# A change to a kernel

A Trainium2 kernel in raw Bass. Each change is traced through the code before it is run; then its result is given, and at the end why.

## The inputs

From the reference program:

~~~python
kernel_name = 'mk_vit_tower_d2_tok_img768_r4_787efd'
~~~

The reference program's inputs, by name, type and shape:

~~~text
x: float32 [64, 64, 64, 3]
L0_tok_W: float32 [768, 192]
L0_tok_b: float32 [192]
L0_tok_pos_emb: float32 [16, 192]
L0_attn_W_qkv: float32 [192, 576]
L0_attn_b_qkv: float32 [576]
L0_ffn_phi: float32 [4, 256, 192]
L0_ffn_w1: float32 [4, 192, 768]
L0_ffn_b1: float32 [4, 768]
L0_ffn_w2: float32 [4, 768, 192]
L0_ffn_b2: float32 [4, 192]
L1_attn_qA: float32 [192, 48]
L1_attn_qB: float32 [48, 192]
L1_attn_kA: float32 [192, 48]
L1_attn_kB: float32 [48, 192]
L1_attn_vA: float32 [192, 48]
L1_attn_vB: float32 [48, 192]
L1_attn_o_w: float32 [192, 192]
L1_ffn_Wg: float32 [192, 4]
L1_ffn_bg: float32 [4]
L1_ffn_Wge: float32 [4, 192, 8]
L1_ffn_bge: float32 [4, 8]
L1_ffn_W1: float32 [32, 192, 768]
L1_ffn_b1: float32 [32, 768]
L1_ffn_W2: float32 [32, 768, 192]
L1_ffn_b2: float32 [32, 192]
~~~

## The kernel

This version passes the check below. Parts that the changes do not touch are left out, as marked.

~~~python
import numpy as np
import concourse.bass as bass
from concourse import mybir
from contextlib import ExitStack
F32 = mybir.dt.float32
BF16 = mybir.dt.bfloat16
U32 = mybir.dt.uint32
I32 = mybir.dt.int32
ACT = mybir.ActivationFunctionType
ALU = mybir.AluOpType
AX = mybir.AxisListType
P = 128
IMAGES, PATCHES, D = 64, 16, 192
TOKENS = IMAGES * PATCHES
TILES = TOKENS // P
TILE_IMAGES = P // PATCHES
KD, NKD = 96, 2
PATCH_CHUNKS = 768 // P
EPS = 1e-5
BIG = float(2.0 ** 100)
SLOT_E, SLOTS, HID = 4, 256, 768
ALL_SLOTS = SLOT_E * SLOTS
SLOT_CHUNKS = ALL_SLOTS // P
HC = HID // P
HALF = HID // 2
# ... lines 26 to 31 stand in the diff
MOE_TILES = (TOPK * TOKENS + EXPERTS * (P - 1)) // P
LANE_BITS = 7
class Chain:
    def __init__(self, eng, sem, base=0, turn=None):
        self.eng, self.sem, self.base, self.n, self.turn = eng, sem, base, 0, turn
    def after(self, ins):
        self.n += 1
        ins.then_inc(self.sem, 1)
        self.eng.wait_ge(self.sem, self.base + self.n)
        if self.turn is not None:
            self.eng.sem_inc(self.turn, 1)
class Scope(ExitStack):
    ended = []
    def __init__(self, nc, stage):
        super().__init__()
        self.nc, self.stage = nc, stage
    def sb(self, name, shape, dt=F32):
        return self.enter_context(self.nc.sbuf_tensor(f"{self.stage}_{name}", shape, dt))
    def ps(self, name, shape, dt=F32):
        return self.enter_context(self.nc.psum_tensor(f"{self.stage}_{name}", shape, dt))
    def sem(self, name):
        sem = self.nc.alloc_semaphore(f"{self.stage}_{name}")
        Scope.ended.append(sem)
        return sem
    @staticmethod
    def retire(nc):
        nc.clear_and_free_semaphores(Scope.ended)
        nc.all_engine_barrier()
        Scope.ended = []
    def block(self):
        return self.enter_context(self.nc.Block())
def keep_busy(pe, g, bank, products):
    for _ in range(products):
        pe.matmul(bank[:, 0:P], g.ident[:], g.ident[:], start=True, stop=True)
def embed(nc, g, xT, tokW, pos_rows, tok_b_rows):
    with Scope(nc, "emb") as s:
        x_sb = s.sb("x", [P, PATCH_CHUNKS, TOKENS])
        w_sb = s.sb("w", [P, PATCH_CHUNKS, D])
        pos = s.sb("pos", [P, D])
        tokb = s.sb("tokb", [P, D])
        acc = [s.ps(f"acc{i}", [P, 512]) for i in range(TILES)]
        w_in = [s.sem(f"w_in{j}") for j in range(PATCH_CHUNKS)]
        rows_in, bias_ready, acc_ready, h_done = (s.sem(n) for n in ("rows_in", "bias_ready", "acc_ready", "h_done"))
        block = s.block()
        @block.sync
        def _(sp):
            for j in range(PATCH_CHUNKS):
                sp.dma_start(w_sb[:, j, :], tokW[:, j, :]).then_inc(w_in[j], 16)
                sp.dma_start(x_sb[:, j, :], xT[:, j, :]).then_inc(w_in[j], 16)
            sp.dma_start(g.phi[:], g.d_phi).then_inc(g.phi_in, 16)
            sp.dma_start(g.w1[:], g.d_w1).then_inc(g.w1_in, 16)
            sp.dma_start(g.w2[:], g.d_w2).then_inc(g.w2_in, 16)
        @block.scalar
        def _(act):
            act.dma_start(g.ident[:], g.d_ident).then_inc(g.ident_in, 16)
            act.dma_start(pos[:], pos_rows).then_inc(rows_in, 16)
            act.dma_start(tokb[:], tok_b_rows).then_inc(rows_in, 16)
        @block.tensor
        def _(pe):
            pe.wait_ge(g.ident_in, 16)
            keep_busy(pe, g, acc[-1], 6)
            for j in range(PATCH_CHUNKS):
                pe.wait_ge(w_in[j], 32)
                for i in range(TILES):
                    mm = pe.matmul(acc[i][:, 0:D], x_sb[:, j, i * P:(i + 1) * P], w_sb[:, j, :],
                                   start=(j == 0), stop=(j == PATCH_CHUNKS - 1))
                    if j == PATCH_CHUNKS - 1:
                        mm.then_inc(acc_ready, 1)
        @block.vector
        def _(dve):
            dve.wait_ge(rows_in, 32)
            dve.tensor_tensor(pos[:], pos[:], tokb[:], ALU.add).then_inc(bias_ready, 1)
            dve.wait_ge(bias_ready, 1)
            for i in range(TILES):
                dve.wait_ge(acc_ready, i + 1)
                dve.tensor_tensor(g.h[:, i, :], acc[i][:, 0:D], pos[:], ALU.add).then_inc(h_done, 1)
            dve.wait_ge(h_done, TILES)
def layernorm(nc, g, stage, banks=None, loads=(), loaded=None):
    with Scope(nc, stage) as s:
# ... lines 111 to 114 left out
        stats_ready, mv_ready, step, var_ready, sd_ready, xn_ready, t_ready, xnT_done = (
# ... lines 116 to 142 left out
        def _(pe):
            pe.wait_ge(g.ident_in, 16)
            keep_busy(pe, g, psT[-1], 16)
            for i in range(TILES):
                pe.wait_ge(xn_ready, i + 1)
                for k in range(NKD):
                    at = (i % 2 * NKD + k) * P
                    tr = pe.transpose(psT[i // 2][0:KD, at:at + P], g.xn[:, i, k * KD:(k + 1) * KD], g.ident[:])
                tr.then_inc(t_ready, 1)
        @block.scalar
        def _(act):
            act.wait_ge(var_ready, 1)
            act.activation(sd[:], ve[:], ACT.Sqrt).then_inc(sd_ready, 1)
            for j in range(TILES // 2):
                act.wait_ge(t_ready, 2 * j + 2)
                for k in range(NKD):
                    src = psT[j][0:KD, :].rearrange("p (i k c) -> p i k c", i=2, k=NKD)[:, :, k, :]
                    dst = g.xnT[:, k, 2 * j * P:(2 * j + 2) * P].rearrange("p (i c) -> p i c", i=2)
                    act.activation(dst, src, ACT.Copy).then_inc(xnT_done, 1)
HEADS_U = 6
KEYS_DEEP = 3
class Attend:
# ... lines 165 to 181 left out
    def scores(self, pe, u, operands):
# ... lines 183 to 186 left out
        for b in range(2):
            q, k = operands(u, b)
            mm = pe.matmul(self.sc[u % 2][:, b, 0:3 * P], q, k, start=True, stop=True)
        mm.then_inc(self.sc_ready, 1)
    def transposes(self, pe, u):
# ... lines 192 to 194 left out
        for hd in range(HEADS_U):
            tr = pe.transpose(self.pt[hd // 4][:, (hd % 4) * P:(hd % 4 + 1) * P], self.prob[:, u % 2, hd, :], self.g.ident[:])
# ... lines 197 to 238 left out
def attention0(nc, g, a):
    DH, GH = 16, 6
# ... lines 241 to 248 left out
        w_in, qk_ready, qk_done, v_ready, v_done, step = (
            s.sem(n) for n in ("w_in", "qk_ready", "qk_done", "v_ready", "v_done", "step"))
# ... lines 251 to 332 left out
            def finish(u):
                i, grp = u // 2, u % 2
                hs = g.h[:, i, grp * 96:(grp + 1) * 96]
                dve.wait_ge(t.av_ready, u + 1)
                dve.tensor_tensor(o[:, u % 2, :].rearrange("p (h d) -> p h d", h=GH),
                                  t.av[u % 2][:, 0:GH * DH].rearrange("p (h d) -> p h d", h=GH),
                                  t.rinv[:, u % 2, :].unsqueeze(2).to_broadcast([P, GH, DH]), ALU.mult).then_inc(t.av_done, 1)
                dve.wait_ge(t.av_done, u + 1)
                c.after(dve.tensor_tensor(hs, hs, o[:, u % 2, :], ALU.add))
# ... lines 342 to 353 left out
def attention1(nc, g, a):
    DH, GH, RANK = 32, 3, 48
# ... lines 356 to 358 left out
    with Scope(nc, "at1") as s:
# ... lines 360 to 368 left out
        w_in, rot_ready, low_ready, low_done, qk_ready, cs_done, rope_done, v_ready, v_done, oT_ready, o_ready, prob_ready, step = (
            s.sem(n) for n in ("w_in", "rot_ready", "low_ready", "low_done", "qk_ready", "cs_done", "rope_done", "v_ready",
                               "v_done", "oT_ready", "o_ready", "prob_ready", "step"))
# ... lines 372 to 385 left out
        parts = [(x, grp, half) for x in range(2) for grp in range(2) for half in range(2)]
# ... lines 387 to 470 left out
        def _(dve):
            c = Chain(dve, step)
            dve.wait_ge(w_in, 16 * len(loads))
            for x in range(2):
                src = wb[:, x, :].rearrange("p (h r d) -> p h r d", h=HEADS_U, r=2)
                dst = wr[:, x, :].rearrange("p (h r d) -> p h r d", h=HEADS_U, r=2)
                dve.tensor_scalar(dst[:, :, 0, :], src[:, :, 1, :], -1.0, None, ALU.mult).then_inc(rot_ready, 1)
                dve.tensor_copy(dst[:, :, 1, :], src[:, :, 0, :]).then_inc(rot_ready, 1)
            for n, (x, grp, half) in enumerate(parts):
                dst = (t.qT[0:KD] if x == 0 else t.kT[:])[:, grp, half * 512:(half + 1) * 512]
# ... lines 481 to 487 left out
            def finish(u):
                dve.wait_ge(o_ready, u + 1)
                dve.tensor_tensor(g.h[:, u, :], g.h[:, u, :], t.av[u % 2][:, 256:256 + D], ALU.add).then_inc(t.av_done, 1)
# ... lines 491 to 509 left out
def slot_weights(nc, g, CT, Dn, zn):
    with Scope(nc, "slw") as s:
# ... lines 512 to 520 left out
            s.sem(n) for n in ("step", "cl_ready", "lg_ready", "cmax_ready", "cexp_ready", "rz_ready", "cw_ready", "tp_ready",
                               "ct_done", "dl_ready", "dsub_ready", "dexp_ready", "dsum_ready", "dn_done"))
        block = s.block()
        def chunks(bank):
# ... lines 525 to 532 left out
        def _(pe):
            pe.wait_ge(g.phi_in, 16)
            def transposed(bank, src, ready):
                for c in range(SLOT_CHUNKS):
                    tr = pe.transpose(chunks(bank)[:, c, :], src[:, c * P:(c + 1) * P], g.ident[:])
                tr.then_inc(ready, 1)
            def logits(i):
                if i >= 2:
                    pe.wait_ge(lg_ready, i - 1)
                for half in range(2):
                    for k in range(NKD):
                        mm = pe.matmul(cl[:, i % 2, half, :], g.xnT[:, k, i * P:(i + 1) * P],
# ... lines 545 to 548 left out
            for i in range(TILES + 1):
# ... lines 550 to 554 left out
                if i >= 1:
                    pe.wait_ge(cw_ready, i)
# ... lines 557 to 562 left out
        def _(act):
            def leave(i):
                act.wait_ge(cl_ready, i + 1)
                if i >= 2:
                    act.wait_ge(dl_ready, i - 1)
                    act.wait_ge(cmax_ready, i - 1)
                act.activation(lg[:, i % 2, :].rearrange("p (a c) -> p a c", a=2), cl[:, i % 2], ACT.Copy).then_inc(lg_ready, 1)
            leave(0)
            for i in range(TILES + 1):
# ... lines 572 to 581 left out
                if i < TILES:
                    act.wait_ge(rz_ready, i + 1)
                    act.activation(ex[:, b, :], ex[:, b, :], ACT.Copy, scale=rz[:, b:b + 1]).then_inc(cw_ready, 1)
                if i >= 1:
                    act.wait_ge(tp_ready, i)
                    act.activation(tile(CT, i - 1), chunks(tp), ACT.Copy).then_inc(ct_done, 1)
                if i < TILES:
                    act.wait_ge(dsub_ready, i + 1)
                    act.activation(tile(Dn, i), tile(Dn, i), ACT.Exp).then_inc(dexp_ready, 1)
        @block.vector
        def _(dve):
# ... lines 593 to 603 left out
            for i in range(TILES):
# ... lines 605 to 609 left out
                dve.wait_ge(cexp_ready, SLOT_E * (i + 1))
                c.after(dve.tensor_reduce(zsum[:, b:b + 1], ze[:, b, :], AX.X, ALU.add))
                dve.reciprocal(rz[:, b:b + 1], zsum[:, b:b + 1]).then_inc(rz_ready, 1)
                if i + 1 < TILES:
                    maximum(i + 1)
                dve.wait_ge(rz_ready, i + 1)
                c.after(dve.tensor_scalar(zn[:, i, :], ze[:, b, :], rz[:, b:b + 1], None, ALU.mult))
                if i >= 1:
                    sums(i - 1)
            sums(TILES - 1)
        @block.gpsimd
        def _(pool):
            for i in range(TILES):
# ... lines 623 to 633 stand in the diff
        b_in, step, g_ready, one, rest1, two, three, b_done, g_out = (
# ... lines 635 to 650 stand in the diff
        @block.tensor
        def _(pe):
            pe.wait_ge(g.w1_in, 16)
# ... lines 654 to 680 stand in the diff
        @block.vector
        def _(dve):
            c = Chain(dve, step)
            dve.wait_ge(b_in, 16)
            c.after(dve.tensor_copy(bp[:, 0, :], b1f[:, 0, :]))
            c.after(dve.tensor_tensor(b1f[:, 1, :], b1f[:, 0, :], bp[:, 0, :], ALU.subtract))
            c.after(dve.tensor_copy(bp[:, 1, :], b1f[:, 1, :]))
            dve.tensor_tensor(bp[:, 2, :], b1f[:, 1, :], bp[:, 1, :], ALU.subtract).then_inc(b_done, 1)
# ... lines 689 to 900 stand in the diff
                                                  zn[:, bass.ds(t, 1), e:e + 1].rearrange("p o e -> p (o e)"),
                                                  acc[:], ALU.mult, ALU.add)
# ... lines 903 to 940 stand in the diff
    SETS = TILES * G1 + TILES
    LOWEST = float(np.finfo(np.float32).min)
    with Scope(nc, "rte") as s:
        wg = s.sb("wg", [KD, NKD, G1 + EXPERTS])
        bg = s.sb("bg", [P, G1 + EXPERTS])
        tri, ones = s.sb("tri", [P, P]), s.sb("ones", [P, P])
        tri32 = s.sb("tri32", [P, EXPERTS, EXPERTS])
        steps = s.sb("steps", [P, TILES])
        lane, tile_lane = s.sb("lane", [P, P]), s.sb("tile_lane", [P, MOE_TILES])
# ... lines 950 to 965 left out
        part = s.sb("part", [P, 2, 2, TILES, G1])
        gate = s.sb("gate", [P, 2, 2, TILES])
        both = s.sb("both", [P, SETS, E1])
# ... lines 969 to 972 left out
        cnt, need, base, incl = (s.sb(n, [P, EXPERTS]) for n in ("cnt", "need", "base", "incl"))
# ... lines 974 to 976 left out
        val_ready, mask_ready, tile_ready, row_in_ready = (s.sem(n) for n in ("val_ready", "mask_ready", "tile_ready", "row_in_ready"))
        quarter = TILES * TOPK // 4
        c_in, lg_ready, ones_ready, diff_ready, exp_ready, sel_ready, pos_ready, in_ready, step = (
            s.sem(n) for n in ("c_in", "lg_ready", "ones_ready", "diff_ready", "exp_ready", "sel_ready", "pos_ready",
                               "in_ready", "step"))
        xn_out, row_ready, owner_ready, owner_out, slot_done = (
            s.sem(n) for n in ("xn_out", "row_ready", "owner_ready", "owner_out", "slot_done"))
# ... lines 984 to 990 left out
        def _(sp):
            sp.dma_start(xn_dram.rearrange("(i p) d -> p i d", p=P), g.xn[:]).then_inc(xn_out, 16)
            sp.wait_ge(xn_out, 16)
# ... lines 994 to 1002 left out
        def _(pe):
            pe.wait_ge(c_in, 16 * len(loads))
            for i in range(TILES):
                for k in range(NKD):
                    mm = pe.matmul(ps_lg[:, i * 36:(i + 1) * 36], g.xnT[:, k, i * P:(i + 1) * P], wg[:, k, :],
                                   start=(k == 0), stop=(k == NKD - 1))
            mm.then_inc(lg_ready, 1)
# ... lines 1010 to 1013 left out
            pe.matmul(ps_cnt[:, 0:EXPERTS], ones[:], cum[:, TILES, :], start=True, stop=True).then_inc(pos_ready, 1)
            pe.wait_ge(owner_ready, 1)
            pe.matmul(ps_cnt[0:1, P:P + MOE_TILES], owner[:], g.ident[:, 0:MOE_TILES], start=True, stop=True).then_inc(owner_out, 1)
            for n in range(TILES * TOPK):
# ... lines 1018 to 1020 left out
                mm = pe.matmul(ps_row[:, 0:2 * MOE_TILES], in_lane[:, n, :], row_in[:, n].rearrange("p a t -> p (a t)"), start=(n == 0), stop=(n == TILES * TOPK - 1))
# ... lines 1022 to 1027 left out
        def _(dve):
# ... lines 1029 to 1098 left out
            for n in range(0, TILES * TOPK, quarter):
                at = slice(n, n + quarter)
# ... lines 1101 to 1114 left out
def expert_tiles(nc, g, a, rt, xn_dram, y_dram):
    DEEP = 3
    ROUNDS = MOE_TILES // DEEP
    with Scope(nc, "ext") as s:
        w1 = s.sb("w1", [KD + 1, DEEP, NKD, HID])
        w2 = s.sb("w2", [P, DEEP, HC, D])
        b2 = s.sb("b2", [P, DEEP, D])
        x = s.sb("x", [P, DEEP, D])
        xT = s.sb("xT", [KD + 1, DEEP, NKD, P])
        H = s.sb("H", [P, DEEP, HC, P])
        y = s.sb("y", [P, DEEP, D])
        xi, yi = ([s.sb(f"{n}{i}", [P, 1], U32) for i in range(DEEP)] for n in ("xi", "yi"))
        hp = [s.ps(f"hp{i}", [P, 2, 512]) for i in range(DEEP)]
        xp, yp = s.ps("xp", [P, 512]), s.ps("yp", [P, 512])
        xi_ready, yi_ready, xp_ready, xT_done, hid_ready, gelu_done, y_ready, y_done, consts, turn = (
            s.sem(n) for n in ("xi_ready", "yi_ready", "xp_ready", "xT_done", "hid_ready", "gelu_done", "y_ready",
                               "y_done", "consts", "turn"))
        w1_in, w2_in, x_in, y_out = ([s.sem(f"{n}{i}") for i in range(DEEP)] for n in ("w1_in", "w2_in", "x_in", "y_out"))
        block = s.block()
        def program(eng, tile):
            for p in range(DEEP):
                tile(p, p, 0, True, False)
            with eng.Fori(1, ROUNDS - 1) as r:
                for p in range(DEEP):
                    tile(DEEP * r + p, p, r, False, False)
            for p in range(DEEP):
                tile(DEEP * (ROUNDS - 1) + p, p, ROUNDS - 1, False, True)
# ... lines 1142 to 1155 left out
        def _(pe):
            pe.wait_ge(consts, 1)
            def transpose_x(t, p, r):
# ... lines 1159 to 1161 left out
                for k in range(NKD):
                    tr = pe.transpose(xp[0:KD, k * P:(k + 1) * P], x[:, p, k * KD:(k + 1) * KD], g.ident[:])
                tr.then_inc(xp_ready, 1)
            def up(t, p, r, first):
# ... lines 1166 to 1169 left out
                for c in range(HC):
                    for k in range(NKD):
                        rows = KD + k
                        mm = pe.matmul(hp[p][:, c // 3, (c % 3) * P:(c % 3 + 1) * P], w1[0:rows, p, k, c * P:(c + 1) * P],
                                       xT[0:rows, p, k, :], start=(k == 0), stop=(k == NKD - 1))
                mm.then_inc(hid_ready, 1)
            def down(t, p, r):
                pe.wait_ge(w2_in[p], 32 * r + 32)
                pe.wait_ge(gelu_done, t + 1)
                if not isinstance(t, int) or t > 0:
                    pe.wait_ge(y_done, t)
                for c in range(HC):
                    mm = pe.matmul(yp[:, 0:D], H[:, p, c, :], w2[:, p, c, :], start=(c == 0), stop=(c == HC - 1))
                mm.then_inc(y_ready, 1)
# ... lines 1184 to 1233 left out
        def _(pool):
            def gather(t, p):
                pool.wait_ge(xi_ready, t + 1)
                pool.sem_inc(turn, 1)
                pool.indirect_dma_start(out=x[:, p, :], out_offset=None, in_=xn_dram,
                                        in_offset=bass.IndirectOffsetOnAxis(ap=xi[p][:], axis=0)).then_inc(x_in[p], 16)
            def scatter(t, p, r, first):
                pool.wait_ge(yi_ready, t + 1)
                pool.wait_ge(y_done, t + 1)
                if not first:
                    pool.wait_ge(y_out[(p - 1) % DEEP], 16 * (r + (p - 1) // DEEP) + 16)
                pool.sem_inc(turn, 1)
# ... lines 1246 to 1259 left out
            pool.wait_ge(turn, 2 * MOE_TILES)
def combine(nc, g, rt, y_dram, out):
    with Scope(nc, "cmb") as s:
        rows = s.sb("rows", [P, TILES, TOPK, D])
        row_in = [s.sem(f"row_in{i}") for i in range(TILES)]
        h_step = [s.sem(f"h_step{i}") for i in range(TILES)]
        by_choice = y_dram[0:TOPK * TOKENS].rearrange("(k i p) d -> i p k d", k=TOPK, i=TILES)
        block = s.block()
        def load(eng, i):
            eng.dma_start(rows[:, i], by_choice[i]).then_inc(row_in[i], 16)
# ... lines 1270 to 1274 left out
        def _(dve):
            for i in range(0, TILES, 2):
                dve.wait_ge(row_in[i], 16)
                dve.wait_ge(row_in[i + 1], 16)
                for k in range(TOPK):
                    for j in (i, i + 1):
                        if k > 0:
                            dve.wait_ge(h_step[j], k)
                        dve.scalar_tensor_tensor(g.h[:, j, :], rows[:, j, k, :], rt.gate[:, j, k:k + 1], g.h[:, j, :],
                                                 ALU.mult, ALU.add).then_inc(h_step[j], 1)
        @block.sync
        def _(sp):
            for i in range(0, TILES, 2):
                load(sp, i)
            for i in range(TILES):
                sp.wait_ge(h_step[i], TOPK)
                sp.dma_start(out[i * P:(i + 1) * P, :], g.h[:, i, :]).then_inc(g.out_done, 16)
            sp.wait_ge(g.out_done, 16 * TILES)
def routed_moe(nc, g, a, out):
    with Scope(nc, "rmoe") as s:
# ... lines 1295 to 1298 left out
        xn_dram = nc.dram_tensor("xn", (TOKENS, D), F32).ap()
        y_dram = nc.dram_tensor("y_by_choice", (TOPK * TOKENS + P, D), F32).ap()
        route(nc, g, a, rt, xn_dram)
        expert_tiles(nc, g, a, rt, xn_dram, y_dram)
        combine(nc, g, rt, y_dram, out)
def build(nc, a, out):
    Scope.ended = []
    with Scope(nc, "vit") as s:
        g = Globals()
        g.h = s.sb("h", [P, TILES, D])
# ... lines 1309 to 1324 stand in the diff
def layouts(x, L0_tok_W, L0_tok_b, L0_tok_pos_emb, L0_attn_W_qkv, L0_attn_b_qkv, L0_ffn_phi, L0_ffn_w1, L0_ffn_b1,
            L0_ffn_w2, L0_ffn_b2, L1_attn_qA, L1_attn_qB, L1_attn_kA, L1_attn_kB, L1_attn_vA, L1_attn_vB, L1_attn_o_w,
            L1_ffn_Wg, L1_ffn_bg, L1_ffn_Wge, L1_ffn_bge, L1_ffn_W1, L1_ffn_b1, L1_ffn_W2, L1_ffn_b2):
    c = np.ascontiguousarray
    kd = lambda w: c(np.asarray(w).reshape(NKD, KD, -1).transpose(1, 0, 2))
    rows = lambda v: c(np.broadcast_to(np.asarray(v).reshape(1, -1), (P, np.asarray(v).size)))
    x = np.asarray(x)
    patches = x.reshape(IMAGES, 4, 16, 4, 16, 3).transpose(0, 1, 3, 2, 4, 5).reshape(TOKENS, 768)
    a = {}
    a["xT"] = c(patches.T.reshape(PATCH_CHUNKS, P, TOKENS).transpose(1, 0, 2))
    a["tokW"] = c(np.asarray(L0_tok_W).reshape(PATCH_CHUNKS, P, D).transpose(1, 0, 2))
    a["pos_rows"] = c(np.tile(np.asarray(L0_tok_pos_emb), (TILE_IMAGES, 1)))
    a["tok_b_rows"] = rows(L0_tok_b)
    a["ident"] = np.eye(P, dtype=np.float32)
    a["wqkv"] = kd(L0_attn_W_qkv)
    bq = np.asarray(L0_attn_b_qkv)
    a["bqk"] = c(bq[0:2 * D].reshape(4, KD).T)
    a["bv_rows"] = rows(bq[2 * D:])
    p = np.arange(KD)
    a["head_mask0"] = (p[:, None] // 16 == np.arange(6)[None, :]).astype(np.float32)
    a["head_mask1"] = (p[:, None] // 32 == np.arange(3)[None, :]).astype(np.float32)
    q = np.arange(P)
    a["mask_q"] = c(np.tile(np.concatenate([
        (q[None, :] // PATCHES == np.arange(8)[:, None]), (q[None, :] % PATCHES == np.arange(16)[:, None])
    ]).astype(np.float32), (1, TILES)))
    mk = np.concatenate([(q[None, :] // PATCHES != np.arange(8)[:, None]),
                         (q[None, :] % PATCHES > np.arange(16)[:, None])]).astype(np.float32) * np.float32(-BIG)
    a["mask_k"] = c(np.broadcast_to(mk[:, None, :], (24, 6, P)))
# ... lines 1353 to 1359 stand in the diff
    both[:, :rank], both[:, 64:] = np.asarray(L1_attn_qA), np.asarray(L1_attn_kA)
    a["qkA"] = kd(both)
    a["qkB"] = np.zeros((64 + rank, 2, D), np.float32)
    a["qkB"][:rank, 0], a["qkB"][64:, 1] = np.asarray(L1_attn_qB), np.asarray(L1_attn_kB)
    a["vA"], a["vB"] = kd(L1_attn_vA), c(np.asarray(L1_attn_vB))
    a["o_w"] = kd(L1_attn_o_w)
    hd = 32
    inv = np.float32(1.0) / np.float32(10000.0) ** (np.arange(0, hd, 2, dtype=np.float32) / np.float32(hd))
    fr = np.outer(np.arange(PATCHES, dtype=np.float32), inv).astype(np.float32)
    emb = np.concatenate([fr, fr], -1)
    table = lambda f: c(np.tile(f(emb).astype(np.float32).T, (3, 512 // PATCHES)))
    a["cosT"], a["sinT"] = table(np.cos), table(np.sin)
    a["wgate"] = kd(np.concatenate([np.asarray(L1_ffn_Wg), np.asarray(L1_ffn_Wge).transpose(1, 0, 2).reshape(D, EXPERTS)], 1))
    a["bgate_rows"] = rows(np.concatenate([np.asarray(L1_ffn_bg), np.asarray(L1_ffn_bge).reshape(-1)]))
# ... lines 1374 to 1399 left out
~~~

## The check

Each version is built for the chip and then run in the instruction-level simulator with its race detector on. The run must end, and the outputs must be finite and agree with the reference within bounds. A version can fail by a data race, a semaphore race, a deadlock, NaN or inf, wrong values, a read of memory that it has not written, or a refusal by the build. The simulator fills memory that was never written with NaN and refuses most reads of bytes that still belong to an earlier tile. The race detector takes semaphore waits and drains, with what follows from them, as order. Queue order serves between TensorE's matmuls and transposes, except in the row-tile case below; on another engine it does not order a compute instruction's write after an earlier compute instruction's read, whatever the distance. It also counts as data races, when nothing orders them, two engines on one PSUM bank and 32-partition quadrant, reads included; two matmuls from different row tiles of one tiling mode into one bank and quadrant; and two Pool instructions in which different Q7 cores both read or both write the same 16 partitions, the cores being counted from each operand's start partition. A wait on an engine's compute instruction covers its earlier compute instructions. Most reads of SBUF or PSUM bytes last written under another tensor's name are refused, padding included.

## Change 1, to the kernel above

~~~diff
--- before.py
+++ after.py
@@ -26,6 +26,8 @@
 PAIRS = ((0, 0), (0, 1), (0, 2), (1, 0), (1, 1), (2, 0))
 PROWS = len(PAIRS) * PATCHES
 BROWS = PROWS + 3
+G_PIECES, D_PIECES = tuple(k for k, _ in PAIRS), tuple(k for _, k in PAIRS)
+G_STORED = 16 * (2 * 3 + len(PAIRS))
 G1, E1 = 4, 8
 EXPERTS = G1 * E1
 TOPK = 4
@@ -623,11 +625,12 @@
                 pool.wait_ge(dsum_ready, i + 1)
                 pool.tensor_tensor(by_image(tile(Dn, i)), by_image(tile(Dn, i)), spread(dsum[:, i % 2]), ALU.mult).then_inc(dn_done, 1)
             pool.wait_ge(dn_done, TILES)
-def hidden_pieces(nc, g, b1, g_dram, b_dram):
+def hidden_pieces(nc, g, Dn, b1, g_dram, d_dram, b_dram):
     WIDE = SLOT_E * HID
+    ALL = WIDE + ALL_SLOTS
     with Scope(nc, "hid") as s:
-        gp = s.sb("gp", [P, 2, 3, WIDE], BF16)
-        rest = s.sb("rest", [P, 2, HID])
+        gp = s.sb("gp", [P, 2, 3, ALL], BF16)
+        rest = s.sb("rest", [P, 2, ALL_SLOTS])
         b1f = s.sb("b1f", [P, 2, WIDE // P])
         bp = s.sb("bp", [P, 3, WIDE // P], BF16)
         gps = [s.ps(f"gps{i}", [P, 2, 512]) for i in range(4)]
@@ -635,16 +638,23 @@
             s.sem(n) for n in ("b_in", "step", "g_ready", "one", "rest1", "two", "three", "b_done", "g_out"))
         out_done = g.g_out
         block = s.block()
-        steps = [(i, e) for i in range(TILES) for e in range(SLOT_E)]
+        STEPS = SLOT_E + 1
+        steps = [(i, e) for i in range(TILES) for e in range(STEPS)]
+        def half_of(e):
+            return 512 if e == 0 else HALF
         @block.sync
         def _(sp):
             sp.dma_start(b1f[:, 0, :], b1).then_inc(b_in, 16)
             sp.wait_ge(b_done, 1)
             sp.dma_start(b_dram.rearrange("k (p c) -> p k c", p=P), bp[:]).then_inc(g_out, 16)
             for i in range(TILES):
+                sp.wait_ge(three, STEPS * i + 1)
+                for row, k in enumerate(D_PIECES):
+                    dst = d_dram[i * TILE_IMAGES:(i + 1) * TILE_IMAGES, row * PATCHES:(row + 1) * PATCHES, :]
+                    sp.dma_start(dst, gp[:, i % 2, k, WIDE:]).then_inc(out_done[i % 2], 16)
                 for half in range(2):
                     at = slice(half * WIDE // 2, (half + 1) * WIDE // 2)
-                    sp.wait_ge(three, SLOT_E * i + 2 * half + 2)
+                    sp.wait_ge(three, STEPS * i + 2 * half + 3)
                     for k in range(3):
                         sp.dma_start(g_dram[k, i * P:(i + 1) * P, at], gp[:, i % 2, k, at]).then_inc(out_done[i % 2], 16)
             sp.wait_ge(g_out, 16)
@@ -654,27 +664,32 @@
             for n, (i, e) in enumerate(steps):
                 if n >= 4:
                     pe.wait_ge(rest1, n - 3)
-                for half in range(2):
-                    for k in range(NKD):
-                        at = e * HID + half * HALF
-                        mm = pe.matmul(gps[n % 4][:, half, 0:HALF], g.xnT[:, k, i * P:(i + 1) * P],
-                                       g.w1[:, k, at:at + HALF], start=(k == 0), stop=(k == NKD - 1))
+                if e == 0:
+                    for c in range(SLOT_CHUNKS):
+                        mm = pe.transpose(gps[n % 4][:, c // 4, (c % 4) * P:(c % 4 + 1) * P], Dn[:, c, i * P:(i + 1) * P], g.ident[:])
+                else:
+                    for half in range(2):
+                        for k in range(NKD):
+                            at = (e - 1) * HID + half * HALF
+                            mm = pe.matmul(gps[n % 4][:, half, 0:HALF], g.xnT[:, k, i * P:(i + 1) * P],
+                                           g.w1[:, k, at:at + HALF], start=(k == 0), stop=(k == NKD - 1))
                 mm.then_inc(g_ready, 1)
         def piece(buf, k, e):
-            return gp[:, buf, k, e * HID:(e + 1) * HID].rearrange("p (a c) -> p a c", a=2)
-        def halves(x):
-            return x.rearrange("p (a c) -> p a c", a=2)
+            at = slice(WIDE, ALL) if e == 0 else slice((e - 1) * HID, e * HID)
+            return gp[:, buf, k, at].rearrange("p (a c) -> p a c", a=2)
+        def left(n, e):
+            return rest[:, n % 2, 0:2 * half_of(e)].rearrange("p (a c) -> p a c", a=2)
         @block.scalar
         def _(act):
             def second(n):
                 i, e = steps[n]
                 act.wait_ge(rest1, n + 1)
-                act.activation(piece(i % 2, 1, e), halves(rest[:, n % 2, :]), ACT.Copy).then_inc(two, 1)
+                act.activation(piece(i % 2, 1, e), left(n, e), ACT.Copy).then_inc(two, 1)
             for n, (i, e) in enumerate(steps):
                 act.wait_ge(g_ready, n + 1)
                 if i >= 2:
-                    act.wait_ge(out_done[i % 2], 96 * (i // 2))
-                act.activation(piece(i % 2, 0, e), gps[n % 4][:, :, 0:HALF], ACT.Copy).then_inc(one, 1)
+                    act.wait_ge(out_done[i % 2], G_STORED * (i // 2))
+                act.activation(piece(i % 2, 0, e), gps[n % 4][:, :, 0:half_of(e)], ACT.Copy).then_inc(one, 1)
                 if n >= 1:
                     second(n - 1)
             second(len(steps) - 1)
@@ -689,212 +704,169 @@
             def third(n):
                 i, e = steps[n]
                 dve.wait_ge(two, n + 1)
-                dve.tensor_tensor(piece(i % 2, 2, e), halves(rest[:, n % 2, :]), piece(i % 2, 1, e), ALU.subtract).then_inc(three, 1)
+                dve.tensor_tensor(piece(i % 2, 2, e), left(n, e), piece(i % 2, 1, e), ALU.subtract).then_inc(three, 1)
             for n, (i, e) in enumerate(steps):
                 dve.wait_ge(one, n + 1)
                 if n >= 2:
                     dve.wait_ge(three, n - 1)
-                dve.tensor_tensor(halves(rest[:, n % 2, :]), gps[n % 4][:, :, 0:HALF], piece(i % 2, 0, e), ALU.subtract).then_inc(rest1, 1)
+                dve.tensor_tensor(left(n, e), gps[n % 4][:, :, 0:half_of(e)], piece(i % 2, 0, e), ALU.subtract).then_inc(rest1, 1)
                 if n >= 1:
                     third(n - 1)
             third(len(steps) - 1)
-def slot_experts(nc, g, CT, Dn, zn, b2_rows, g_dram, b_dram):
-    TP = TILE_IMAGES // 2
+def slot_experts(nc, g, CT, zn, b2_rows, g_dram, d_dram, b_dram):
+    OPS, WIDTH = 6, 1024
+    BLOCKS = HID // 32
+    BODY = 2 * TILE_IMAGES
+    LOADS = len(PAIRS) + 1
+    ORDER = [0, 2, 4, 6, 1, 3, 5, 7]
     with Scope(nc, "sle") as s:
-        UT = s.sb("UT", [P, HC, SLOT_E, TILE_IMAGES, PATCHES])
-        H = s.sb("H", [P, 8, HID])
         G = s.sb("G", [BROWS, 2, SLOT_E * HID], BF16)
-        dp = s.sb("dp", [P, 2, SLOT_CHUNKS, BROWS], BF16)
-        rest = s.sb("rest", [P, 2, SLOT_CHUNKS, PATCHES])
         dT = s.sb("dT", [BROWS, 2, ALL_SLOTS], BF16)
         cw = s.sb("cw", [P, 2, SLOT_CHUNKS, 2 * PATCHES])
-        U = s.sb("U", [P, HID])
         b2 = s.sb("b2", [P, SLOT_E, D])
         acc = s.sb("acc", [P, D])
-        identb = s.sb("identb", [P, P], BF16)
+        UT = s.sb("UT", [P, 2, BLOCKS, P])
+        H = s.sb("H", [P, 2, SLOT_CHUNKS * HID])
         hp = [s.ps(f"hp{i}", [P, 2, 512]) for i in range(2)]
         up = s.ps("up", [P, 2, 512])
-        dps = s.ps("dps", [P, 1024], BF16)
-        tps = s.ps("tps", [P, 512])
-        b_in, consts, identb_ready, turn, step, pstep, pieces_ready, cw_ready, dps_ready, dT_ready, hid_ready, gelu_done, mix_done, \
-            u_ready, ut_ready, ut_done, y_ready, y_done = (s.sem(n) for n in (
-                "b_in", "consts", "identb_ready", "turn", "step", "pstep", "pieces_ready", "cw_ready", "dps_ready", "dT_ready", "hid_ready",
-                "gelu_done", "mix_done", "u_ready", "ut_ready", "ut_done", "y_ready", "y_done"))
+        yps = s.ps("yps", [P, 512])
+        b_in, cw_zero, ones, cw_ready, hid_ready, gelu_done, mix_done, ut_done, y_ready, y_done, turn, step = (
+            s.sem(n) for n in ("b_in", "cw_zero", "ones", "cw_ready", "hid_ready", "gelu_done", "mix_done", "ut_done",
+                               "y_ready", "y_done", "turn", "step"))
         g_in = [s.sem(f"g_in{i}") for i in range(2)]
-        cw_zero = s.sem("cw_zero")
         block = s.block()
-        G_STORED = 16 * 3 * 2 * TILES // 2
-        ORDER = [0, 2, 4, 6, 1, 3, 5, 7]
-        BEFORE = [[], [(1, 0)], [], [(1, 1)], [], [], [], []]
-        OWN = [[], [], [], [], [], [(0, 0)], [], [(0, 1)]]
-        POOL_STEPS = 5
-        def program(eng, pair):
-            pair(0, None, True, 0, None)
-            with eng.Fori(1, TP) as j:
-                pair(j, None, False, j, None)
-            with eng.Fori(1, TILES) as t:
-                pair(TP * t, t - 1, False, 0, None)
-                with eng.Fori(1, TP) as j:
-                    pair(TP * t + j, None, False, j, t)
+        def parts(k):
+            out = []
+            for j in range(2):
+                at, end = WIDTH * k + 512 * j, WIDTH * k + 512 * (j + 1)
+                while at < end:
+                    q = at // HID
+                    to = min(end, (q + 1) * HID)
+                    out.append((j, at - (end - 512), ORDER[q], at - q * HID, to - at))
+                    at = to
+            return out
+        def program(eng, image):
+            for m in range(BODY):
+                image(m, m, 0, True)
+            with eng.Fori(1, IMAGES // BODY) as r:
+                for m in range(BODY):
+                    image(BODY * r + m, m, r, False)
         @block.sync
         def _(sp):
             sp.dma_start(b2[:].rearrange("p e d -> p (e d)"), b2_rows).then_inc(b_in, 16)
             for p in range(2):
                 sp.dma_start(G[PROWS:BROWS, p, :], b_dram).then_inc(b_in, 16)
-            sp.wait_ge(g.g_out[0], G_STORED)
-            def pair(r, prev, first, j, tile):
-                if prev is not None:
-                    sp.wait_ge(g.g_out[1], G_STORED)
-                for p in range(2):
-                    n = 2 * r + p
-                    if not first:
-                        sp.wait_ge(hid_ready, 8 * n - 8)
-                    row = 0
-                    for k, copies in ((0, 3), (1, 2), (2, 1)):
-                        src = g_dram[k, bass.ds(n * PATCHES, PATCHES), :]
-                        for c in range(copies):
-                            sp.dma_start(G[row:row + PATCHES, p, :], src).then_inc(g_in[p], 16)
-                            row += PATCHES
-            program(sp, pair)
+            sp.wait_ge(g.g_out[0], G_STORED * TILES // 2)
+            def image(n, m, r, first):
+                p = m % 2
+                if first and m == TILE_IMAGES:
+                    sp.wait_ge(g.g_out[1], G_STORED * TILES // 2)
+                if not (first and m < 2):
+                    sp.wait_ge(hid_ready, OPS * (n - 1))
+                sp.dma_start(dT[0:PROWS, p, :], d_dram[bass.ds(n, 1)].rearrange("o r c -> (o r) c")).then_inc(g_in[p], 16)
+                for row, k in enumerate(G_PIECES):
+                    sp.dma_start(G[row * PATCHES:(row + 1) * PATCHES, p, :], g_dram[k, bass.ds(n * PATCHES, PATCHES), :]).then_inc(g_in[p], 16)
+            program(sp, image)
         @block.gpsimd
         def _(pool):
-            pool.memset(dp[:, :, :, PROWS:], 1.0).then_inc(consts, 1)
-            pool.wait_ge(consts, 1)
+            pool.memset(dT[PROWS:BROWS], 1.0).then_inc(ones, 1)
+            pool.wait_ge(ones, 1)
             pool.wait_ge(cw_zero, 1)
-            def pieces(n, p, first, image):
-                c = Chain(pool, pstep, base=POOL_STEPS * n, turn=turn)
-                if not first:
-                    pool.wait_ge(dps_ready, n - 1)
+            def image(n, m, r, first):
+                p = m % 2
+                if not (first and m < 2):
+                    pool.wait_ge(mix_done, 4 * n - 4)
                     pool.sem_inc(turn, 1)
-                q = PATCHES
-                src = Dn[:, :, bass.ds(image * PATCHES, PATCHES)]
-                d = dp[:, p]
-                c.after(pool.tensor_copy(d[:, :, 0:q], src))
-                c.after(pool.tensor_tensor(rest[:, p], src, d[:, :, 0:q], ALU.subtract))
-                c.after(pool.tensor_copy(d[:, :, q:2 * q], rest[:, p]))
-                c.after(pool.tensor_tensor(d[:, :, 2 * q:3 * q], rest[:, p], d[:, :, q:2 * q], ALU.subtract))
-                c.after(pool.tensor_copy(d[:, :, 3 * q:5 * q], d[:, :, 0:2 * q]))
-                pool.tensor_copy(d[:, :, 5 * q:6 * q], d[:, :, 0:q]).then_inc(pieces_ready, 1)
-            def pair(r, prev, first, j, tile):
-                for p in range(2):
-                    n = 2 * r + p
-                    pieces(n, p, first, n)
-                    if not first:
-                        pool.wait_ge(mix_done, 4 * n - 4)
-                        pool.sem_inc(turn, 1)
-                    pool.tensor_copy(cw[:, p, :, p * PATCHES:(p + 1) * PATCHES], CT[:, :, bass.ds(n * PATCHES, PATCHES)]).then_inc(cw_ready, 1)
-            program(pool, pair)
-            pieces(IMAGES, 0, False, IMAGES - 1)
+                pool.tensor_copy(cw[:, p, :, p * PATCHES:(p + 1) * PATCHES], CT[:, :, bass.ds(n * PATCHES, PATCHES)]).then_inc(cw_ready, 1)
+            program(pool, image)
+            pool.wait_ge(turn, IMAGES - 2)
         @block.tensor
         def _(pe):
             pe.wait_ge(b_in, 48)
-            pe.wait_ge(identb_ready, 1)
+            pe.wait_ge(ones, 1)
             pe.wait_ge(g.w2_in, 16)
-            def transpose_pieces(n, p, chunks):
-                if chunks[0] == 0:
-                    pe.wait_ge(pieces_ready, n + 1)
-                    pe.wait_ge(dT_ready, n)
-                for c in chunks:
-                    tr = pe.transpose(dps[0:BROWS, c * P:(c + 1) * P], dp[:, p, c, :], identb[:])
-                if chunks[-1] == SLOT_CHUNKS - 1:
-                    tr.then_inc(dps_ready, 1)
-            def mix(n, p, r, grp, half):
-                pe.wait_ge(gelu_done, 8 * n + 4 * grp + 4)
-                if half == 0 and grp == 0:
+            def hidden(n, p, k, start):
+                if not (start and k < 2):
+                    pe.wait_ge(gelu_done, OPS * n + k - 1)
+                for j, off, c, at, width in parts(k):
+                    mm = pe.matmul(hp[k % 2][:, j, off:off + width], dT[:, p, c * P:(c + 1) * P],
+                                   G[:, p, (c // 2) * HID + at:(c // 2) * HID + at + width], start=True, stop=True)
+                mm.then_inc(hid_ready, 1)
+            def mix(n, p, grp, pair, first_pair):
+                pe.wait_ge(gelu_done, OPS * n + 3 * grp + 3)
+                if grp == 0:
                     pe.wait_ge(cw_ready, n + 1)
-                if p == 0 and grp == 0 and not (isinstance(r, int) and r == 0):
-                    pe.wait_ge(u_ready, 2 * r - 1 + half)
-                for e in range(SLOT_E):
-                    mm = pe.matmul(up[32 * e:32 * e + 32, half, 0:HALF], cw[:, p, 2 * e + grp, :],
-                                   H[:, 4 * grp + e, half * HALF:(half + 1) * HALF],
-                                   start=(p == 0 and grp == 0), stop=(p == 1 and grp == 1))
-                mm.then_inc(mix_done, 1)
-            def transpose_u(r, part):
-                pe.wait_ge(u_ready, 2 * r + part + 1)
-                pe.wait_ge(ut_done, 2 * r + part + 1)
-                for c in range(3):
-                    at = (3 * part + c) * P
-                    tr = pe.transpose(tps[:, c * P:(c + 1) * P], U[:, at:at + P], g.ident[:])
-                tr.then_inc(ut_ready, 1)
-            def down(t):
-                pe.wait_ge(ut_done, 2 * TP * (t + 1) + 1)
-                for e in range(SLOT_E):
-                    for c in range(HC):
-                        mm = pe.matmul(tps[:, 0:D], UT[:, c, e, :, :], g.w2[:, e * HC + c, :],
-                                       start=(e == 0 and c == 0), stop=(e == SLOT_E - 1 and c == HC - 1))
-                mm.then_inc(y_ready, 1)
-            def pair(r, prev, first, j, tile):
-                for p in range(2):
-                    n = 2 * r + p
-                    start = first and p == 0
-                    if start:
-                        transpose_pieces(0, 0, range(SLOT_CHUNKS))
-                    pe.wait_ge(dT_ready, n + 1)
-                    pe.wait_ge(g_in[p], 96 * r + 96)
-                    for q in range(SLOT_CHUNKS):
-                        c = ORDER[q]
-                        if not (start and q < 2):
-                            pe.wait_ge(gelu_done, 8 * n + q - 1)
-                        for half in range(2):
-                            at = (c // 2) * HID + half * HALF
-                            mm = pe.matmul(hp[q % 2][:, half, 0:HALF], dT[:, p, c * P:(c + 1) * P],
-                                           G[:, p, at:at + HALF], start=True, stop=True)
-                        mm.then_inc(hid_ready, 1)
-                        if not start:
-                            for grp, half in BEFORE[q]:
-                                mix(n - 1, 1 - p, r - 1 + p, grp, half)
-                        for grp, half in OWN[q]:
-                            mix(n, p, r, grp, half)
-                        if q in (2, 4):
-                            transpose_pieces(n + 1, 1 - p, range(2 * q - 4, 2 * q))
-                        if q == (6, 0)[p] and not first:
-                            if tile is not None and p == 0:
-                                pe.wait_ge(y_done, tile)
-                            transpose_u(r - 1, p)
-                        if q == 6 and prev is not None and p == 1:
-                            down(prev)
-            program(pe, pair)
-            for grp, half in sum(BEFORE, []):
-                mix(IMAGES - 1, 1, IMAGES // 2 - 1, grp, half)
-            transpose_u(IMAGES // 2 - 1, 0)
-            transpose_u(IMAGES // 2 - 1, 1)
-            down(TILES - 1)
+                for half in range(2):
+                    if p == 0 and grp == 0 and not first_pair:
+                        pe.wait_ge(ut_done, 2 * pair - 1 + half)
+                    for e in range(SLOT_E):
+                        at = (4 * grp + e) * HID + half * HALF
+                        mm = pe.matmul(up[32 * e:32 * e + 32, half, 0:HALF], cw[:, p, 2 * e + grp, :], H[:, p, at:at + HALF],
+                                       start=(p == 0 and grp == 0), stop=(p == 1 and grp == 1))
+                    mm.then_inc(mix_done, 1)
+            def down(tile, par, blocks):
+                if blocks[0] == 0:
+                    pe.wait_ge(ut_done, 8 * tile + 8)
+                    if not isinstance(tile, int) or tile > 0:
+                        pe.wait_ge(y_done, tile)
+                for b in blocks:
+                    mm = pe.matmul(yps[:, 0:D], UT[:, par, b, :], g.w2[:, b, :], start=(b == 0), stop=(b == BLOCKS - 1))
+                if blocks[-1] == BLOCKS - 1:
+                    mm.then_inc(y_ready, 1)
+            def image(n, m, r, first):
+                p = m % 2
+                start = first and m == 0
+                j = m % TILE_IMAGES
+                def down_part(which):
+                    if 1 <= j <= 6 and not (first and m < TILE_IMAGES):
+                        tile = 2 * r + m // TILE_IMAGES - 1
+                        at = 4 * (j - 1) + 2 * which
+                        down(tile, (m // TILE_IMAGES - 1) % 2, range(at, at + 2))
+                if start:
+                    pe.wait_ge(g_in[0], 16 * LOADS)
+                else:
+                    pe.wait_ge(g_in[p], 16 * LOADS * (BODY // 2 * r + m // 2 + 1))
+                for which in range(2):
+                    hidden(n, p, 3 * which, start)
+                    hidden(n, p, 3 * which + 1, start)
+                    if not start:
+                        mix(n - 1, 1 - p, which, BODY // 2 * r + (m - 1) // 2, first and m <= 2)
+                    hidden(n, p, 3 * which + 2, start)
+                    down_part(which)
+            program(pe, image)
+            for grp in range(2):
+                mix(IMAGES - 1, 1, grp, IMAGES // 2 - 1, False)
+            down(TILES - 1, (TILES - 1) % 2, range(BLOCKS))
         @block.scalar
         def _(act):
             for k in range(2):
-                act.wait_ge(g.g_out[k], G_STORED)
-            def pair(r, prev, first, j, tile):
-                for p in range(2):
-                    n = 2 * r + p
-                    for q in range(SLOT_CHUNKS):
-                        act.wait_ge(hid_ready, 8 * n + q + 1)
-                        grp = q // 4
-                        if q % 4 == 0 and not (first and p == 0):
-                            act.wait_ge(mix_done, 4 * n + 2 * grp - 2)
-                        act.activation(H[:, q, :].rearrange("p (a c) -> p a c", a=2), hp[q % 2][:, :, 0:HALF],
-                                       ACT.Gelu_apprx_tanh).then_inc(gelu_done, 1)
-            program(act, pair)
+                act.wait_ge(g.g_out[k], G_STORED * TILES // 2)
+            def image(n, m, r, first):
+                p = m % 2
+                for k in range(OPS):
+                    act.wait_ge(hid_ready, OPS * n + k + 1)
+                    if k % 3 == 0 and not (first and m < 2):
+                        act.wait_ge(mix_done, 4 * n - 6 + 2 * (k // 3))
+                    act.activation(H[:, p, WIDTH * k:WIDTH * (k + 1)], hp[k % 2][:].rearrange("p a c -> p (a c)"),
+                                   ACT.Gelu_apprx_tanh).then_inc(gelu_done, 1)
+            program(act, image)
         @block.vector
         def _(dve):
             dve.memset(cw[:], 0.0).then_inc(cw_zero, 1)
-            dve.tensor_copy(identb[:], g.ident[:]).then_inc(identb_ready, 1)
-            dve.sem_inc(ut_done, 1)
             FIN = 4
-            def leave_pieces(n, p):
-                dve.wait_ge(dps_ready, n + 1)
-                dve.tensor_copy(dT[:, p, :], dps[0:BROWS, :]).then_inc(dT_ready, 1)
-            def leave_u(r, half):
-                dve.wait_ge(mix_done, 8 * r + 7 + half)
-                dve.tensor_copy(U[:, half * HALF:(half + 1) * HALF], up[:, half, 0:HALF]).then_inc(u_ready, 1)
-            def leave_ut(r, part, j):
-                dve.wait_ge(ut_ready, 2 * r + part + 1)
-                dve.tensor_copy(UT[:, 3 * part:3 * part + 3, :, bass.ds(2 * j, 2), :],
-                                tps[:, 0:3 * P].rearrange("p (c e o n) -> p c e o n", c=3, e=SLOT_E, n=PATCHES)).then_inc(ut_done, 1)
+            def leave(pair, m, r, first):
+                par, j = m // TILE_IMAGES, (m % TILE_IMAGES) // 2
+                for half in range(2):
+                    dve.wait_ge(mix_done, 8 * pair + 7 + half)
+                    if half == 0 and j == 0 and not first:
+                        dve.wait_ge(y_ready, 2 * r + par - 1)
+                    dve.transpose(UT[:, par, half * (BLOCKS // 2):(half + 1) * (BLOCKS // 2), 32 * j:32 * j + 32],
+                                  up[:, half, 0:HALF].rearrange("p (b c) -> p b c", c=32)).then_inc(ut_done, 1)
             def finish(t):
                 c = Chain(dve, step, base=FIN * t)
                 dve.wait_ge(y_ready, t + 1)
                 ht = g.h[:, bass.ds(t, 1), :].rearrange("p o d -> p (o d)")
-                dve.tensor_tensor(acc[:], tps[:, 0:D], ht, ALU.add).then_inc(y_done, 1)
+                dve.tensor_tensor(acc[:], yps[:, 0:D], ht, ALU.add).then_inc(y_done, 1)
                 dve.wait_ge(y_done, t + 1)
                 for e in range(SLOT_E):
                     op = dve.scalar_tensor_tensor(acc[:] if e < SLOT_E - 1 else ht, b2[:, e, :],
@@ -903,38 +875,26 @@
                     if e < SLOT_E - 1:
                         c.after(op)
                 op.then_inc(step, 1)
-            def pair(r, prev, first, j, tile):
-                if first:
-                    leave_pieces(0, 0)
-                j_before = TP - 1 if prev is not None else j - 1
-                if not first:
-                    leave_u(r - 1, 0)
-                    leave_u(r - 1, 1)
-                leave_pieces(2 * r + 1, 1)
-                if not first:
-                    leave_ut(r - 1, 0, j_before)
-                    leave_ut(r - 1, 1, j_before)
-                leave_pieces(2 * r + 2, 0)
-                if prev is not None:
-                    finish(prev)
+            def image(n, m, r, first):
+                if m % 2 == 0:
+                    return
+                tile = 2 * r + m // TILE_IMAGES
+                if m % TILE_IMAGES == TILE_IMAGES - 1 and not (first and m < TILE_IMAGES):
+                    finish(tile - 1)
+                leave(BODY // 2 * r + m // 2, m, r, first)
             dve.wait_ge(b_in, 48)
-            program(dve, pair)
-            for half in range(2):
-                leave_u(IMAGES // 2 - 1, half)
-            for part in range(2):
-                leave_ut(IMAGES // 2 - 1, part, TP - 1)
+            program(dve, image)
             finish(TILES - 1)
             dve.wait_ge(step, FIN * TILES)
 def soft_moe(nc, g, a):
+    g_dram = nc.dram_tensor("g_pieces", (3, TOKENS, SLOT_E * HID), BF16).ap()
+    d_dram = nc.dram_tensor("d_pieces", (IMAGES, PROWS, ALL_SLOTS), BF16).ap()
+    b_dram = nc.dram_tensor("b_pieces", (3, SLOT_E * HID), BF16).ap()
     with Scope(nc, "smoe") as s:
-        CT = s.sb("CT", [P, SLOT_CHUNKS, TOKENS])
         Dn = s.sb("Dn", [P, SLOT_CHUNKS, TOKENS])
-        zn = s.sb("zn", [P, TILES, SLOT_E])
-        g_dram = nc.dram_tensor("g_pieces", (3, TOKENS, SLOT_E * HID), BF16).ap()
-        b_dram = nc.dram_tensor("b_pieces", (3, SLOT_E * HID), BF16).ap()
-        slot_weights(nc, g, CT, Dn, zn)
-        hidden_pieces(nc, g, a["b1"], g_dram, b_dram)
-        slot_experts(nc, g, CT, Dn, zn, a["b2_rows"], g_dram, b_dram)
+        slot_weights(nc, g, g.CT, Dn, g.zn)
+        hidden_pieces(nc, g, Dn, a["b1"], g_dram, d_dram, b_dram)
+    return g_dram, d_dram, b_dram
 class Globals:
     pass
 def route(nc, g, a, rt, xn_dram):
@@ -1309,16 +1269,21 @@
         g.xn = s.sb("xn", [P, TILES, D])
         g.xnT = s.sb("xnT", [KD, NKD, TOKENS])
         g.ident = s.sb("ident", [P, P])
-        g.phi = s.sb("phi", [KD, NKD, ALL_SLOTS])
-        g.w1 = s.sb("w1", [KD, NKD, SLOT_E * HID])
-        g.w2 = s.sb("w2", [P, SLOT_E * HC, D])
         g.g_out = [nc.alloc_semaphore(f"pieces_out{i}") for i in range(2)]
         g.d_phi, g.d_w1, g.d_w2, g.d_ident = a["phi"], a["w1"], a["w2"], a["ident"]
         g.phi_in, g.w1_in, g.w2_in, g.ident_in, g.out_done = (nc.alloc_semaphore(n) for n in ("phi_in", "w1_in", "w2_in", "ident_in", "out_done"))
-        embed(nc, g, a["xT"], a["tokW"], a["pos_rows"], a["tok_b_rows"])
-        attention0(nc, g, a)
-        layernorm(nc, g, "ln1")
-        soft_moe(nc, g, a)
+        with Scope(nc, "keep") as kept:
+            g.w2 = kept.sb("w2", [P, HID // 32, D])
+            g.CT = kept.sb("CT", [P, SLOT_CHUNKS, TOKENS])
+            g.zn = kept.sb("zn", [P, TILES, SLOT_E])
+            with Scope(nc, "pre") as pre:
+                g.phi = pre.sb("phi", [KD, NKD, ALL_SLOTS])
+                g.w1 = pre.sb("w1", [KD, NKD, SLOT_E * HID])
+                embed(nc, g, a["xT"], a["tokW"], a["pos_rows"], a["tok_b_rows"])
+                attention0(nc, g, a)
+                layernorm(nc, g, "ln1")
+                stored = soft_moe(nc, g, a)
+            slot_experts(nc, g, g.CT, g.zn, a["b2_rows"], *stored)
         Scope.retire(nc)
         attention1(nc, g, a)
         routed_moe(nc, g, a, out)
@@ -1353,7 +1318,7 @@
     a["phi"] = kd(np.asarray(L0_ffn_phi).reshape(ALL_SLOTS, D).T)
     a["w1"] = kd(np.asarray(L0_ffn_w1).transpose(1, 0, 2).reshape(D, SLOT_E * HID))
     a["b1"] = c(np.asarray(L0_ffn_b1).reshape(P, SLOT_E * HID // P))
-    a["w2"] = c(np.asarray(L0_ffn_w2).reshape(SLOT_E * HC, P, D).transpose(1, 0, 2))
+    a["w2"] = c(np.asarray(L0_ffn_w2).reshape(SLOT_E, HID // 32, 32, D).transpose(0, 2, 1, 3).reshape(P, HID // 32, D))
     a["b2_rows"] = rows(L0_ffn_b2)
     rank = np.asarray(L1_attn_qA).shape[1]
     both = np.zeros((D, 64 + rank), np.float32)
~~~

### Trace

1. The hunks in order.
- Constants: `G_PIECES`, `D_PIECES`, `G_STORED` = 16·(6+6) = 192.
- `hidden_pieces` head: `gp` widens to 4096 columns, `rest` to 1024, with five steps a tile. SP adds six `d_dram` stores and shifts its `three` waits.
- PE and ACT: step e=0 transposes `Dn` into `gps`; `piece`, `left`, the `out_done` wait.
- DVE and `slot_experts`: `dT` comes from DRAM, `H` and `UT` are doubled, a DVE transpose reads `up`, `yps` is new, the body holds 16 images.
- DVE `image`; `soft_moe` returns the DRAM tensors.
- `build`: scopes `keep` (`w2`, `CT`, `zn`) and `pre` (`phi`, `w1`).
- `layouts`: `w2` becomes [32e+c, b, D].

2. Space, in bytes per partition. Globals 20992, `keep` 18432+32768+128 = 51328, `pre` 32768. `hidden_pieces` adds `Dn` 32768, `gp` 49152, `rest` 8192, `b1f` and `bp` 336: 195536, about 17 KiB under 208 KiB. `slot_experts` adds 96000 to 72320: 168320. Its PSUM is 4+2+1 = 7 banks. The buffers of `attention0`, which now live beside `CT`, are left out.

3. Stores in `hidden_pieces`. Tile i has steps 5i to 5i+4. `three >= 5i+1` covers e=0; `5i+3` covers e=1,2, columns 0:1536; `5i+5` covers e=3,4. `third` waits on `two`, which follows `rest1` and `one`, so all three pieces are written. Each tile posts 12·16 = 192 on `out_done[i % 2]`. ACT waits for 192 at i=2 and 576 at i=7. Could a later store fill that count? Tile i's stores need `three`, which lies behind this wait, so only the full earlier set meets it. The final value is 768 = `G_STORED * TILES // 2`.

4. Step e=0. Chunk c goes to bank c//4, columns (c%4)·128, in fp32, filling 2×512. `half_of(0)` = 512 reads exactly that. `pe.wait_ge(rest1, n - 3)` frees `gps[n % 4]`, and `dve.wait_ge(three, n - 1)` frees `rest[n % 2]`. Partitions are (image, patch), the order of `d_dram[8 images, 16 rows, :]`. Row block r holds D piece `PAIRS[r][1]` against G piece `PAIRS[r][0]`.

5. Do new buffers land on `gp` while its stores still read it? `hidden_pieces` ends without waiting on `out_done`. Counting in allocation order after `keep`, `gp` spans 65536 to 114688. `G`, `dT`, `cw`, `b2`, `acc` end at 22272, `UT` at 46848, `H` at 96000. Only `H` overlaps, and its one writer first runs `act.wait_ge(g.g_out[k], G_STORED * TILES // 2)` for both k. `UT` is also first written after a mix, hence after a Gelu.

6. Loads. SP waits `g_out[0]` at 768 before image 0 and `g_out[1]` before image 8, the first of tile 1. `hid_ready >= 6(n-1)` gives 6 at n=2 and 372 at n=63: all six groups of image n-2 have read `dT[p]` and `G[p]`. Seven loads post 112. PE waits 112·(8r + m//2 + 1): 112 at n=1, 1008 at n=16, 3584 at n=63. The next loads on that semaphore need PE's progress past the wait. Rows 96:99 come from the Pool memset, which starts at partition 96 and is waited through `ones`, and from `b_dram`, waited through `b_in` 48.

7. `parts`. k=0 gives j=0: q0, 512 wide; j=1: q0 at 512, 256 wide, offset 0, then q1 at 0, offset 256. k=5 ends at 6144 in q7. No part crosses a bank. Two `start=True` matmuls share a bank; the Trainium skill, "PSUM — Partial Sum Buffer", states that this flag clears bits and keeps data, and nothing accumulates here. `gelu_done >= 6n+k-1` is the Gelu two steps back, the last reader of `hp[k % 2]`.

8. `H` and `mix`. Group 0 is columns 0:3072, k=0..2, chunks `ORDER[0:4]` = 2e; group 1 holds 2e+1. Both match `cw[:, p, 2 * e + grp, :]`. `mix` waits 6n+3·grp+3. Image n posts `mix_done` 4n+1 to 4n+4. ACT waits 4n-6 at k=0 and 4n-4 at k=3: at n=2 these are 2 and 4, image 0's two groups, issued during image 1. Pool waits 4n-4 before rewriting `cw[p]`. `turn` counts 62 and the wait is 62.

9. `up`. `ut_done` lost its pre-increment; do the waits follow? `leave(pair, half)` posts 2·pair+half+1. The start of pair q waits 2q-1+half: 1 and 2 at q=1 (n=3), the two leaves of pair 0. Pair 0 is skipped at m=1. `leave` waits 8·pair+7+half, the last group of the odd image: 7, 8, and 255, 256 for pair 31, posted by the tail mixes. The halves are separate banks, each guarded by its own count. The four outputs are column tiles on separate quadrants.

10. The DVE transpose. The Trainium skill, "VectorE: DVE Perf Modes", describes independent 32×32 blocks. `up[32e+s, 32b+c]` goes to `UT[32e+c, b, 32j+s]`, and `w2` row 32e+c, block b matches, so one contraction sums e and c. Four pairs fill 128 tokens. VectorE may read fp32 PSUM and has one PSUM input here. The skill lists this path as SBUF to SBUF; whether a PSUM source with a three-dimensional view is accepted, the Trainium skill does not say.

11. `down`. j=1..6 with two parts covers blocks 0 to 23. At m=9, r=0: tile 0, parity 0, wait `ut_done` 8, posted after the mix in image 8. At r=1, m=1: tile 1, parity (-1)%2 = 1, waits 16 and `y_done` 1. `finish(0)` runs at m=15 and needs `y_ready` 1 from image 14, so no cycle forms. `leave` for tile T≥2 waits `y_ready` T-1, which is `down(T-2)`, the last reader of `UT[par]`. The tail waits 64 and `y_done` 7.

12. `acc`. The last op of `finish(t-1)` reads `acc` with no wait after it, and `finish(t)` overwrites it. Is that ordered? `finish(t-1)` precedes the leave that posts 8t+8; `down(t)` waits for that value, and `finish(t)` waits `y_ready` t+1. A wait on a compute instruction covers the engine's earlier compute instructions, so the chain holds, t=7 included.

13. Removed blocks. The waits on `pieces_ready`, `dps_ready`, `dT_ready`, `u_ready`, `ut_ready` and `identb_ready` leave with their buffers; `dT` is now guarded by step 6.

14. No printed line gives a race, a cycle, an unwritten read or a wrong index. What stays open is the build: the transpose operands of step 10, the store shape of step 4 and the register-valued waits of a 16-image body. The riskiest new access is the write of `H` over `gp`, closed by ACT's waits on `g.g_out`. The forecast is a pass.

Verdict before the run: it passes the check (chance of passing: 66 in 100).

### Result

The version passed the check. It also gave the right result on a Trainium2 chip.

## Why change 1 passed

A near version failed with a data race:

~~~text
RaceCondition: Serialization hazard (Pool instruction with Q7 core 0 writing SBUF partitions 96-111 then Pool instruction with Q7 core 6 writing SBUF partitions 96-111): the earlier instruction is Pool instruction #62 and engine Pool is only synchronized with Pool instructions through #61 when the current instruction issues; two Q7 cores both reading, or both writing, the same 16 SBUF partitions at the same time can corrupt data and hang the Pool engine (seen on trn2 hardware). Make the Pool engine wait for the earlier instruction's completion before it issues the current one.
Earlier instruction:
[cut]
~~~

From that version to this one:

~~~diff
--- before.py
+++ after.py
@@ -771,4 +771,5 @@
         def _(pool):
             pool.memset(dT[PROWS:BROWS], 1.0).then_inc(ones, 1)
+            pool.wait_ge(ones, 1)
             pool.wait_ge(cw_zero, 1)
             def image(n, m, r, first):
~~~

The weak place is the new Pool instruction `pool.memset(dT[PROWS:BROWS], 1.0)`, which writes partitions 96 to 98. The next Pool instruction is `pool.tensor_copy(cw[:, p, ...], CT[...])` over all 128 partitions; images 0 and 1 skip the `mix_done` wait.

The rule comes from the check and the message: two Q7 cores writing the same 16 partitions unordered is a race, with cores counted from the operand's start partition, even across tensors. The memset is then core 0 on 96-111 and the copy core 6, likely the message's pair, whose instruction text is cut. `pool.wait_ge(ones, 1)` makes Pool wait for the memset to complete. `pool.wait_ge(cw_zero, 1)` follows only VectorE's memset, and `pe.wait_ge(ones, 1)` holds only TensorE.

The Trainium skill, "GPSIMD Engine Reference", agrees that consecutive Pool instructions are no barrier between cores. The near version on a chip is not run.

The earlier kernel's Pool memset of `dp` started at partition 0 and was followed by `pool.wait_ge(consts, 1)`.

The trace in hindsight. Steps 3, 6, 8, 9, 11 and 12 carried the forecast: 192, 576, 768, 372, 3584, 255 and 256 recount correctly. Step 6 noted that the memset "starts at partition 96 and is waited through `ones`" but treated it only as a supply of rows for TensorE; its Pool neighbour, the copy into `cw`, was examined only in step 8, for the reuse of `cw[p]`, and never against the memset, so the line separating the two versions went unnamed. Step 5 rested on a guessed allocation order, and step 2 could not sum `attention0`'s left-out buffers. The result settles step 14's doubts: the `dve.transpose` from `up`, the `d_dram` store shape and the 16-image body built, and gave right values on the chip.

To carry over. When a change adds a Pool instruction whose operand starts at a partition other than 0, check the next Pool instruction for the same 16-partition group, even in another tensor. Look for a Pool-side wait on the first one's semaphore; a wait by another engine does not order the two.
